# A change to a kernel

A Trainium2 kernel in Tile. Each change is traced through the code before it is run; then its result is given, and at the end why.

## The reference

~~~python
import numpy as np
import jax
import jax.numpy as jnp
def _softmax(x, axis=-1):
    return jax.nn.softmax(x, axis=axis)
def _gelu(x):
    return jax.nn.gelu(x, approximate=True)
def _silu(x):
    return jax.nn.silu(x)
def _sigmoid(x):
    return jax.nn.sigmoid(x)
def _layernorm(x, axis=-1, eps=1e-5):
    m = jnp.mean(x, axis=axis, keepdims=True)
    v = jnp.var(x, axis=axis, keepdims=True)
    return (x - m) / jnp.sqrt(v + eps)
def _scatter_add(tgt, idx, src, axis=0):
    return tgt.at[idx].add(src)
def _segment_sum(src, seg, n):
    return jax.ops.segment_sum(src, seg, n)
kernel_name = 'mk_adj_preln_d1_adj_1024_03d2e8'
def setup_inputs(seed: int = 0):
    np.random.seed(seed)
    _w = jnp.asarray
    def _rec_inputs():
        import jax
        import jax.numpy as jnp
        _gk = jax.random.key(seed)
        x = 7.22e-05 + 1 * jax.random.normal(jax.random.fold_in(_gk, 1), (3327, 1024), jnp.float32)
        _a = jax.random.bernoulli(jax.random.fold_in(_gk, 2), 0.00240457, (3327, 3327))
        _a = jnp.logical_or(_a, jnp.swapaxes(_a, -1, -2))
        _a = jnp.logical_or(_a, jnp.eye(3327, dtype=bool))
        adj = _a.astype(jnp.int32)
        return x, adj
    x, adj = _rec_inputs()
    def _L0_gnn_setup():
        import jax, jax.numpy as jnp
        import numpy as np
        N, D, O = (8192, 1024, 1024)
        key = jax.random.key(seed)
        ks = jax.random.split(key, 6)
        s = 1.0 / np.sqrt(D)
        x = jax.random.normal(ks[0], (N, D), dtype=jnp.float32)
        adj = jax.random.randint(ks[1], (N, N), 0, 2, dtype=jnp.int32)
        Wf = jax.random.normal(ks[2], (D, D), dtype=jnp.float32) * s
        Wg = jax.random.normal(ks[3], (D, D), dtype=jnp.float32) * s
        W = jax.random.normal(ks[4], (D, O), dtype=jnp.float32) * s
        bf = jnp.zeros((D,), dtype=jnp.float32)
        bg = jnp.zeros((D,), dtype=jnp.float32)
        bW = jnp.zeros((O,), dtype=jnp.float32)
        return {'x': x, 'adj': adj, 'Wf': Wf, 'bf': bf, 'Wg': Wg, 'bg': bg, 'W': W, 'bW': bW}
    _L0_gnn_all = _L0_gnn_setup()
    _L0_gnn_in = {k: v for k, v in _L0_gnn_all.items() if k in ('Wf', 'bf', 'Wg', 'bg', 'W', 'bW', )}
    del _L0_gnn_all
    return {
        "x": x,
        "adj": adj,
        "L0_gnn_Wf": _L0_gnn_in["Wf"],
        "L0_gnn_bf": _L0_gnn_in["bf"],
        "L0_gnn_Wg": _L0_gnn_in["Wg"],
        "L0_gnn_bg": _L0_gnn_in["bg"],
        "L0_gnn_W": _L0_gnn_in["W"],
        "L0_gnn_bW": _L0_gnn_in["bW"],
    }
def reference(x, adj, L0_gnn_Wf, L0_gnn_bf, L0_gnn_Wg, L0_gnn_bg, L0_gnn_W, L0_gnn_bW):
    import jax
    import jax.numpy as jnp
    def _L0_gnn_ref(x, adj, Wf, bf, Wg, bg, W, bW):
        import jax, jax.numpy as jnp
        import numpy as np
        N, D, O = (8192, 1024, 1024)
        NEG = jnp.float32(-9000000000000000.0)
        f = x @ Wf + bf
        g = x @ Wg + bg
        e = jax.nn.relu(f @ g.T)
        scores = jnp.where(adj > 0, e, NEG)
        attention = jax.nn.softmax(scores, axis=1)
        x_W = x @ W + bW
        return attention @ x_W
    h = jnp.maximum(_layernorm(x, axis=-1), 0.0)
    x = x + _L0_gnn_ref(h, adj, L0_gnn_Wf, L0_gnn_bf, L0_gnn_Wg, L0_gnn_bg, L0_gnn_W, L0_gnn_bW)
    return x
~~~

## The kernel

This version passes the check below.

~~~python
from contextlib import ExitStack
import concourse.bass as bass
import concourse.tile as tile
from concourse import mybir
from concourse.masks import make_identity, make_lower_triangular, make_upper_triangular
from concourse._compat import with_exitstack
FP = mybir.dt.float32
I32 = mybir.dt.int32
AF = mybir.ActivationFunctionType
ALU = mybir.AluOpType
AX = mybir.AxisListType
PSUM = bass.MemoryType.PSUM
DRAM = bass.MemoryType.DRAM
NEG = -9000000000000000.0
BIG = 3.0e38
EPS = 1e-5
BF = mybir.dt.bfloat16
SEG = 16
KM = 40
KL = 24
MORE = 2
NBIN = 48
CAPS = [37, 25, 23, 22, 21, 21, 20, 20, 19, 19, 18, 18, 17, 17, 17, 16, 16, 15, 15, 15, 14, 14, 13, 13, 12, 11]
ORDER = [24, *range(24), 25]
ONE_CHUNK = 16
AHEAD = 3
LAG = 4
@with_exitstack
def dense_path(
    ctx: ExitStack,
    tc: tile.TileContext,
    x: bass.AP,
    adj: bass.AP,
    Wf: bass.AP,
    bf: bass.AP,
    Wg: bass.AP,
    bg: bass.AP,
    W: bass.AP,
    bW: bass.AP,
    out: bass.AP,
):
    nc = tc.nc
    N, D = x.shape
    O = W.shape[1]
    P = 128
    CB = 512
    KD = D // P
    NT = (N + P - 1) // P
    NB = (N + CB - 1) // CB
    TPB = CB // P
    OH = O // CB
    R = 2
    def rows(t):
        return min(P, N - t * P)
    def cols(b):
        return min(CB, N - b * CB)
    const = ctx.enter_context(tc.tile_pool(name="const", bufs=1))
    big = ctx.enter_context(tc.tile_pool(name="big", bufs=1))
    dram = ctx.enter_context(tc.tile_pool(name="dram", bufs=1, space=DRAM))
    ident = const.tile([P, P], FP, name="ident")
    make_identity(nc, ident)
    eps = const.tile([P, 1], FP, name="eps")
    nc.gpsimd.memset(eps, EPS)
    bf_sb = const.tile([P, KD], FP, name="bf_sb")
    bg_sb = const.tile([P, KD], FP, name="bg_sb")
    T = [big.tile([P, KD, cols(b)], FP, name=f"T{b}") for b in range(NB)]
    xw_d = [dram.tile([rows(t), O], FP, name=f"xw_d{t}") for t in range(NT)]
    fT_d = [dram.tile([P, KD, rows(t)], FP, name=f"fT_d{t}") for t in range(NT)]
    with tc.tile_pool(name="weights", bufs=2) as wpool:
        def load_weight(w, name):
            w_sb = wpool.tile([P, KD, w.shape[1]], FP, tag="w", name=name)
            for k in range(KD):
                nc.gpsimd.dma_start(w_sb[:, k, :], w[k * P : (k + 1) * P, :])
            return w_sb
        with tc.tile_pool(name="ln", bufs=3) as ln, tc.tile_pool(name="lnc", bufs=1) as lnc, tc.tile_pool(
            name="p_tr", bufs=3, space=PSUM
        ) as p_tr, tc.tile_pool(name="p_xw", bufs=4, space=PSUM) as p_xw:
            bW_sb = lnc.tile([P, O], FP, name="bW_sb")
            def normed_T(t):
                n = rows(t)
                xt = ln.tile([P, D], FP, name="xt")
                nc.sync.dma_start(xt[:n], x[t * P : t * P + n, :])
                st = ln.tile([P, D // CB, 6], FP, name="st")
                for c in range(D // CB):
                    nc.vector.bn_stats(st[:n, c, :], xt[:n, c * CB : (c + 1) * CB])
                mv = ln.tile([P, 2], FP, name="mv")
                nc.vector.bn_aggr(mv[:n], st[:n])
                rstd = ln.tile([P, 1], FP, name="rstd")
                nc.scalar.activation(rstd[:n], mv[:n, 1:2], AF.Sqrt, bias=eps[:n])
                nc.vector.reciprocal(rstd[:n], rstd[:n])
                nc.vector.tensor_scalar(
                    xt[:n], xt[:n], mv[:n, 0:1], rstd[:n], op0=ALU.subtract, op1=ALU.mult
                )
                b, c0 = t // TPB, (t % TPB) * P
                for k0 in range(0, KD, 4):
                    ps = p_tr.tile([P, 4, P], FP, name="ps_tr")
                    for k in range(4):
                        nc.tensor.transpose(
                            ps[:, k, :n], xt[:n, (k0 + k) * P : (k0 + k + 1) * P], ident[:n, :n]
                        )
                    nc.scalar.activation(T[b][:, k0 : k0 + 4, c0 : c0 + n], ps[:, :, :n], AF.Relu)
            def xw_rows(t):
                n = rows(t)
                b, c0 = t // TPB, (t % TPB) * P
                xw = ln.tile([P, O], FP, name="xw")
                for o in range(OH):
                    ps = p_xw.tile([P, CB], FP, name="ps_xw")
                    for k in range(KD):
                        nc.tensor.matmul(
                            ps[:n],
                            T[b][:, k, c0 : c0 + n],
                            W_sb[:, k, o * CB : (o + 1) * CB],
                            start=(k == 0),
                            stop=(k == KD - 1),
                        )
                    nc.vector.tensor_add(
                        xw[:n, o * CB : (o + 1) * CB], ps[:n], bW_sb[:n, o * CB : (o + 1) * CB]
                    )
                nc.sync.dma_start(xw_d[t], xw[:n])
            W_sb = load_weight(W, "W_sb")
            nc.gpsimd.dma_start(bW_sb, bass.AP(tensor=bW.tensor, offset=bW.offset, ap=[[0, P], [1, O]]))
            nc.gpsimd.dma_start(bf_sb, bf.rearrange("(k p) -> p k", p=P))
            nc.gpsimd.dma_start(bg_sb, bg.rearrange("(k p) -> p k", p=P))
            Wf_sb = load_weight(Wf, "Wf_sb")
            normed_T(0)
            for t in range(NT):
                if t + 1 < NT:
                    normed_T(t + 1)
                xw_rows(t)
        with tc.tile_pool(name="stage", bufs=2) as stage, tc.tile_pool(
            name="p_fg", bufs=8, space=PSUM
        ) as p_fg:
            def project_T(b, w_sb, bias):
                n = cols(b)
                s = stage.tile([P, KD, CB], FP, name="s")
                for d in range(KD):
                    ps = p_fg.tile([P, CB], FP, name="ps_fg")
                    for k in range(KD):
                        nc.tensor.matmul(
                            ps[:, :n],
                            w_sb[:, k, d * P : (d + 1) * P],
                            T[b][:, k, :],
                            start=(k == 0),
                            stop=(k == KD - 1),
                        )
                    nc.scalar.activation(s[:, d, :n], ps[:, :n], AF.Identity, bias=bias[:, d : d + 1])
                return s
            for b in range(NB):
                s = project_T(b, Wf_sb, bf_sb)
                for t in range(b * TPB, min(NT, (b + 1) * TPB)):
                    c0 = (t % TPB) * P
                    nc.sync.dma_start(fT_d[t], s[:, :, c0 : c0 + rows(t)])
            Wg_sb = load_weight(Wg, "Wg_sb")
            for b in range(NB):
                s = project_T(b, Wg_sb, bg_sb)
                nc.vector.tensor_copy(T[b], s[:, :, : cols(b)])
    fpool = ctx.enter_context(tc.tile_pool(name="fT", bufs=2))
    spool = ctx.enter_context(tc.tile_pool(name="scores", bufs=2))
    ptpool = ctx.enter_context(tc.tile_pool(name="PT", bufs=1))
    apool = ctx.enter_context(tc.tile_pool(name="adj", bufs=3))
    mpool = ctx.enter_context(tc.tile_pool(name="limit", bufs=2))
    xwpool = ctx.enter_context(tc.tile_pool(name="xw", bufs=4))
    opool = ctx.enter_context(tc.tile_pool(name="res", bufs=2))
    small = ctx.enter_context(tc.tile_pool(name="small", bufs=4))
    p_s = ctx.enter_context(tc.tile_pool(name="p_s", bufs=2, space=PSUM))
    p_t = ctx.enter_context(tc.tile_pool(name="p_t", bufs=2, space=PSUM))
    p_o = ctx.enter_context(tc.tile_pool(name="p_o", bufs=1, space=PSUM))
    def attention(t):
        n = rows(t)
        fT = fpool.tile([P, KD, P], FP, name="fT")
        nc.sync.dma_start(fT[:, :, :n], fT_d[t])
        S = spool.tile([P, N], FP, name="S")
        mx = small.tile([P, NB], FP, name="mx")
        for b in range(NB):
            w = cols(b)
            a = apool.tile([P, CB], I32, name="a")
            nc.gpsimd.dma_start(a[:n, :w], adj[t * P : t * P + n, b * CB : b * CB + w])
            lim = mpool.tile([P, CB], FP, name="lim")
            nc.vector.tensor_scalar(lim[:n, :w], a[:n, :w], 0.0, BIG, op0=ALU.is_gt, op1=ALU.mult)
            nc.vector.tensor_scalar(lim[:n, :w], lim[:n, :w], NEG, None, op0=ALU.add)
            ps = p_s.tile([P, CB], FP, name="ps_s")
            for k in range(KD):
                nc.tensor.matmul(
                    ps[:n, :w], fT[:, k, :n], T[b][:, k, :], start=(k == 0), stop=(k == KD - 1)
                )
            sb = S[:n, b * CB : b * CB + w]
            nc.vector.scalar_tensor_tensor(sb, ps[:n, :w], 0.0, lim[:n, :w], op0=ALU.max, op1=ALU.min)
            nc.vector.tensor_reduce(mx[:n, b : b + 1], sb, AX.X, ALU.max)
        nmx = small.tile([P, 1], FP, name="nmx")
        nc.vector.tensor_reduce(nmx[:n], mx[:n], AX.X, ALU.max, negate=True)
        rs = small.tile([P, 1], FP, name="rs")
        nc.scalar.activation(S[:n], S[:n], AF.Exp, bias=nmx[:n], accum_out=rs[:n])
        nc.vector.reciprocal(rs[:n], rs[:n])
        return S, rs
    def transpose(t, S, PT):
        n = rows(t)
        c0 = (t % R) * P
        for g, j0 in enumerate(range(0, NT, 4)):
            js = range(j0, min(NT, j0 + 4))
            ps = p_t.tile([P, 4, P], FP, name="ps_t")
            for j in js:
                nc.tensor.transpose(
                    ps[: rows(j), j - j0, :n], S[:n, j * P : j * P + rows(j)], ident[:n, :n]
                )
            full = sum(rows(j) == P for j in js)
            for m, i0, i1 in ((P, 0, full), (rows(js[-1]), full, len(js))):
                if i1 > i0:
                    to, of = PT[:m, j0 + i0 : j0 + i1, c0 : c0 + n], ps[:m, i0:i1, :n]
                    if g % 2:
                        nc.scalar.copy(to, of)
                    else:
                        nc.vector.tensor_copy(to, of)
    def output(ts, PT, rss):
        acc = {
            (t, o): p_o.tile([P, CB], FP, name=f"acc{t % R}_{o}") for t in ts for o in range(OH)
        }
        for j in range(NT):
            m = rows(j)
            xw = xwpool.tile([P, O], FP, name="xw2")
            nc.sync.dma_start(xw[:m], xw_d[j])
            for t in ts:
                n = rows(t)
                c0 = (t % R) * P
                for o in range(OH):
                    nc.tensor.matmul(
                        acc[t, o][:n],
                        PT[:m, j, c0 : c0 + n],
                        xw[:m, o * CB : (o + 1) * CB],
                        start=(j == 0),
                        stop=(j == NT - 1),
                    )
        for t in ts:
            n = rows(t)
            r = opool.tile([P, O], FP, name="r")
            nc.gpsimd.dma_start(r[:n], x[t * P : t * P + n, :])
            for o in range(OH):
                ro = r[:n, o * CB : (o + 1) * CB]
                nc.vector.scalar_tensor_tensor(
                    ro, acc[t, o][:n], rss[t][:n], ro, op0=ALU.mult, op1=ALU.add
                )
            nc.gpsimd.dma_start(out[t * P : t * P + n, :], r[:n])
    S, rss = {}, {}
    PT = None
    for t in range(NT + 1):
        if t < NT:
            S[t], rss[t] = attention(t)
        if t:
            u = t - 1
            if u % R == 0:
                PT = ptpool.tile([P, NT, R * P], FP, name="PT")
            transpose(u, S[u], PT)
            if u % R == R - 1 or u == NT - 1:
                output(range(u - u % R, u + 1), PT, rss)
@with_exitstack
def edge_path(ctx: ExitStack, tc: tile.TileContext, x, adj, Wf, bf, Wg, bg, W, bW, out, flag):
    nc = tc.nc
    N, D = x.shape
    O = W.shape[1]
    P = 128
    CB = 512
    KD = D // P
    QB = 342
    QW = 3 * QB
    NT = (N + P - 1) // P
    OH = O // CB
    SW = -(-N // SEG)
    PW = KL + 1
    def rows(t):
        return min(P, N - t * P)
    def pieces(t):
        n = rows(t)
        m = n - n % 16
        return [(0, m), (m, n - m)] if 0 < m < n else [(0, n)]
    const = ctx.enter_context(tc.tile_pool(name="const", bufs=1))
    wts = ctx.enter_context(tc.tile_pool(name="wts", bufs=1))
    dram = ctx.enter_context(tc.tile_pool(name="dram", bufs=1, space=DRAM))
    hd = dram.tile([N, D], FP, name="hd")
    pd = dram.tile([N, PW], I32, name="pd")
    cd = dram.tile([N, SEG * 8], FP, name="cd")
    ident = const.tile([P, P], FP, name="ident")
    make_identity(nc, ident)
    iotak = const.tile([P, KM], FP, name="iotak")
    nc.gpsimd.iota(iotak, pattern=[[1, KM]], base=0, channel_multiplier=0, allow_small_or_imprecise_dtypes=True)
    bads = const.tile([P, 3], FP, name="bads")
    nc.gpsimd.memset(bads, 0.0)
    perm = const.tile([P, NT], I32, name="perm")
    final = const.tile([P, 1], I32, name="final")
    A_sb = wts.tile([P, KD, QW], FP, name="A_sb")
    vb = wts.tile([P, QW], FP, name="vb")
    with ExitStack() as part1:
        pool1 = lambda name, bufs, **kw: part1.enter_context(tc.tile_pool(name=name, bufs=bufs, **kw))
        c1 = pool1("c1", 1)
        wrow = pool1("wrow", 2)
        wT = pool1("wT", 2)
        ln = pool1("ln", 6)
        lnj = pool1("lnj", 1)
        kpool = pool1("key", 5)
        cpool = pool1("cand", 2)
        candp = pool1("candp", 4)
        p_tr = pool1("p_tr", 2, space=PSUM)
        p_mm = pool1("p_mm", 4, space=PSUM)
        p_c = pool1("p_c", 1, space=PSUM)
        eps = c1.tile([P, 1], FP, name="eps")
        nc.gpsimd.memset(eps, EPS)
        HW = SEG // 2 * SW
        iotaj = c1.tile([P, HW], FP, name="iotaj")
        nc.gpsimd.iota(iotaj, pattern=[[1, HW]], base=1, channel_multiplier=0, allow_small_or_imprecise_dtypes=True)
        iotap = c1.tile([P, P], FP, name="iotap")
        nc.gpsimd.iota(iotap, pattern=[[1, P]], base=0, channel_multiplier=0, allow_small_or_imprecise_dtypes=True)
        held = p_c.tile([P, NBIN + KL + SEG * 8], FP, name="held")
        iotad, lst, pos = held[:, :NBIN], held[:, NBIN : NBIN + KL], held[:, NBIN + KL :]
        nc.vector.tensor_copy(iotad, iotap[:, :NBIN])
        part = c1.tile([P, 1], FP, name="part_no")
        nc.gpsimd.iota(part, pattern=[[0, 1]], base=0, channel_multiplier=1, allow_small_or_imprecise_dtypes=True)
        tri = c1.tile([P, P], BF, name="tri")
        make_upper_triangular(nc, tri, val=1.0, diag=False)
        low = c1.tile([P, P], BF, name="low")
        make_lower_triangular(nc, low, val=1.0, diag=True)
        onesd = c1.tile([P, NBIN], FP, name="onesd")
        nc.gpsimd.memset(onesd, 1.0)
        pay = c1.tile([P, NT, PW], I32, name="pay")
        deg = pay.bitcast(FP)[:, :, KL]
        half = c1.tile([P, 1], FP, name="half")
        cnt = c1.tile([P, NT], FP, name="cnt")
        rp = c1.tile([P, NT], FP, name="rp")
        oh = c1.tile([P, NT, NBIN], BF, name="oh")
        nc.gpsimd.memset(deg, 1.0)
        nc.gpsimd.memset(cnt, 1.0)
        nc.gpsimd.memset(rp, float(P * 2 * NT))
        nc.gpsimd.memset(oh[:, NT - 1, :], 0.0)
        pre = p_c.tile([P, NBIN], FP, name="pre")
        rs, xs, stats, cands = {}, {}, {}, {}
        def load(t):
            n = rows(t)
            r = rs[t] = kpool.tile([P, N], FP, name="r")
            xt = xs[t] = ln.tile([P, D], FP, name="xt")
            for b, m in pieces(t):
                nc.sync.dma_start(r.bitcast(I32)[b : b + m], adj[t * P + b : t * P + b + m, :])
            for b, m in pieces(t):
                nc.sync.dma_start(xt[b : b + m], x[t * P + b : t * P + b + m, :])
        def degrees(t):
            n, r = rows(t), rs[t]
            a = r.bitcast(I32)
            for i, (b, e) in enumerate([(0, HW), (HW, N)] if t >= NT - 2 else [(0, N)]):
                to = deg[:n, t : t + 1] if not i else half[:n]
                nc.scalar.activation(r[:n, b:e], a[:n, b:e], AF.Sign, accum_out=to)
                if i:
                    nc.scalar.activation(deg[:n, t : t + 1], deg[:n, t : t + 1], AF.Identity, bias=half[:n])
        def keys(t):
            n, r = rows(t), rs[t]
            for b, e in ((0, HW), (HW, N)):
                nc.gpsimd.tensor_mul(r[:n, b:e], r[:n, b:e], iotaj[:n, : e - b])
        def measured(t):
            n, xt = rows(t), xs[t]
            stats[t] = ln.tile([P, 1], FP, name="nmr"), ln.tile([P, 1], FP, name="rstd")
            if t % 2:
                st = lnj.tile([P, D // CB, 6], FP, name="st")
                for c in range(D // CB):
                    nc.vector.bn_stats(st[:n, c, :], xt[:n, c * CB : (c + 1) * CB])
                xs[t, 0] = mv = ln.tile([P, 2], FP, name="mv")
                nc.vector.bn_aggr(mv[:n], st[:n])
        def rooted(t):
            n, xt = rows(t), xs[t]
            nmr, rstd = stats[t]
            if t % 2:
                mv = xs[t, 0]
                nc.scalar.activation(nmr[:n], mv[:n, 0:1], AF.Copy, scale=-1.0)
                nc.scalar.activation(rstd[:n], mv[:n, 1:2], AF.Sqrt, bias=eps[:n])
            else:
                sums = lnj.tile([P, 2], FP, name="sums")
                j = lnj.tile([P, D], BF, name="lnj")
                nc.scalar.activation(j[:n], xt[:n], AF.Copy, accum_out=sums[:n, 0:1])
                nc.scalar.activation(nmr[:n], sums[:n, 0:1], AF.Copy, scale=-1.0 / D)
                j = lnj.tile([P, D], BF, name="lnj")
                nc.scalar.activation(j[:n], xt[:n], AF.Square, bias=nmr[:n], accum_out=sums[:n, 1:2])
                nc.scalar.activation(rstd[:n], sums[:n, 1:2], AF.Sqrt, bias=eps[:n], scale=1.0 / D)
        def inverted(t):
            rstd = stats[t][1]
            nc.vector.reciprocal(rstd[: rows(t)], rstd[: rows(t)])
        def scaled(t):
            n, xt = rows(t), xs[t]
            nmr, rstd = stats[t]
            nc.scalar.activation(nmr[:n], nmr[:n], AF.Copy, scale=rstd[:n])
            nc.scalar.activation(xt[:n], xt[:n], AF.Relu, bias=nmr[:n], scale=rstd[:n])
            for b, m in pieces(t):
                nc.scalar.dma_start(hd[t * P + b : t * P + b + m, :], xt[b : b + m])
        def left(t):
            for b, m in pieces(t):
                nc.scalar.dma_start(cd[t * P + b : t * P + b + m, :], cands[t][b : b + m])
        def edges(t):
            n, r = rows(t), rs[t]
            cand = cands[t] = candp.tile([P, SEG * 8], FP, name="cand")
            for s in range(SEG):
                nc.vector.max(cand[:n, s * 8 : s * 8 + 8], r[:n, s * SW : min(N, (s + 1) * SW)])
            nc.vector.tensor_scalar(
                pos[:n], cand[:n], 0.0, None, op0=ALU.is_gt, op1=ALU.add, accum_out=cnt[:n, t : t + 1]
            )
            upper = slice(SEG // 2 * 8, None)
            nc.vector.scalar_tensor_tensor(
                cand[:n, upper], pos[:n, upper], float(HW), cand[:n, upper], op0=ALU.mult, op1=ALU.add
            )
            for i in range(0, KL, 8):
                nc.vector.max(lst[:n, i : i + 8], cand[:n])
                if i + 8 < KL:
                    nc.vector.match_replace(cand[:n], lst[:n, i : i + 8], cand[:n], 0.0)
            nc.vector.tensor_scalar(pay[:n, t, :KL], lst[:n], 1.0, -1.0, op0=ALU.max, op1=ALU.add)
            nc.vector.tensor_scalar(oh[:n, t, :], iotad[:n], deg[:n, t : t + 1], None, op0=ALU.is_equal)
        def counted(t):
            n = rows(t)
            nc.tensor.matmul(pre, tri, oh[:, t, :], start=(t == 0), stop=False, skip_group_check=True)
            hit = cpool.tile([P, NBIN], FP, name="hit")
            nc.vector.scalar_tensor_tensor(
                hit[:n], pre[:n], 1.0, oh[:n, t, :], op0=ALU.mult, op1=ALU.mult, accum_out=rp[:n, t : t + 1]
            )
            nc.tensor.matmul(pre, low, oh[:, t, :], start=False, stop=(t == NT - 1), skip_group_check=True)
        def store_lists(t0, t1):
            full = min(t1, N // P)
            if full > t0:
                nc.scalar.dma_start(
                    pd[t0 * P : full * P, :].rearrange("(t p) k -> p t k", p=P), pay[:, t0:full, :]
                )
            if t1 > full:
                for b, m in pieces(full):
                    nc.scalar.dma_start(pd[full * P + b : full * P + b + m, :], pay[b : b + m, full, :])
        WgT = c1.tile([P, KD, QW], FP, name="WgT")
        bfT = c1.tile([P, KD], FP, name="bfT")
        bgT = c1.tile([P, KD], FP, name="bgT")
        nc.gpsimd.memset(WgT[:, :, D:], 0.0)
        nc.gpsimd.dma_start(bfT, bf.rearrange("(k p) -> p k", p=P))
        nc.gpsimd.dma_start(bgT, bg.rearrange("(k p) -> p k", p=P))
        nc.gpsimd.tensor_copy(WgT[:, :, D], bgT)
        emptied = []
        def empty(which):
            for e in [e for e in emptied if which(e)]:
                emptied.remove(e)
                e[2]()
        def transposed(t, to, wr):
            for g in range(0, KD, 4):
                ps = p_tr.tile([P, 4, P], FP, name="ps_tr")
                for k in range(4):
                    nc.tensor.transpose(ps[:, k, :], wr[:, (g + k) * P : (g + k + 1) * P], ident)
                emptied.append((t, to, lambda g=g, ps=ps: nc.scalar.copy(to[:, g : g + 4, :], ps)))
        def making_A():
            WfTs = {}
            def load_Wf(t, c):
                WfTs[c] = WfT = wT.tile([P, KD, P], FP, name="WfT")
                if c == KD:
                    nc.scalar.copy(WfT, bfT[:, :, None].to_broadcast([P, KD, P]))
                    return
                wr = wrow.tile([P, D], FP, name="wr")
                nc.sync.dma_start(wr, Wf[c * P : (c + 1) * P, :])
                transposed(t, WfT, wr)
            def product(t, c, o):
                empty(lambda e: e[1] is WfTs[c])
                ps = p_mm.tile([P, CB], FP, name="ps_A")
                for k in range(KD):
                    nc.tensor.matmul(
                        ps[:, :QB], WfTs[c][:, k, :], WgT[:, k, o : o + QB], start=(k == 0), stop=(k == KD - 1)
                    )
                to = A_sb[:, c, o : o + QB] if c < KD else vb[:, o : o + QB]
                emptied.append((t + 1, ps, lambda: nc.scalar.copy(to, ps[:, :QB])))
            load_Wf((yield), 0)
            for c in range(KD + 1):
                product((yield), c, 0)
                product((yield), c, QB)
                if c < KD:
                    load_Wf((yield), c + 1)
                product((yield), c, 2 * QB)
        making, steps = making_A(), 0
        next(making)
        NSTEP, T0, T1 = 4 * (KD + 1), KD // 2, NT - 1
        for i in range(NT + 3):
            empty(lambda e: e[0] < i)
            if i < NT:
                load(i)
                if i < T0:
                    for c in (2 * i, 2 * i + 1):
                        wr = wrow.tile([P, D], FP, name="wr")
                        nc.sync.dma_start(wr, Wg[c * P : (c + 1) * P, :])
                        transposed(i, WgT[:, :, c * P : (c + 1) * P], wr)
                degrees(i)
                keys(i)
                measured(i)
            late = NT - 2
            if i - 3 < late and i >= 3:
                scaled(i - 3)
            if i >= NT:
                for t in range(late, NT) if i == NT else ():
                    inverted(t)
                    scaled(t)
            if i < NT and (i % 2 == 0 or i >= late):
                rooted(i)
            if i and (i - 1) % 2 and i - 1 < late:
                rooted(i - 1)
            if i and i <= NT:
                edges(i - 1)
                if i - 1 < late:
                    inverted(i - 1)
            if i >= 3:
                left(i - 3)
            if i > LAG and i <= NT:
                counted(i - 1 - LAG)
            if i >= 7 and i % 4 == 3:
                store_lists(i - 7, i - 3)
            while T0 <= i < T1 and steps * (T1 - T0) < NSTEP * (i + 1 - T0):
                try:
                    making.send(i)
                except StopIteration:
                    pass
                steps += 1
        for t in range(NT - LAG, NT):
            counted(t)
        store_lists(24, NT)
        caps = c1.tile([P, NT], FP, name="caps")
        for i, cap in enumerate(CAPS):
            nc.gpsimd.memset(caps[:, i : i + 1], float(cap))
        incl = c1.tile([P, NBIN], FP, name="incl")
        nc.vector.tensor_tensor_scan(incl, onesd, pre, 0.0, op0=ALU.mult, op1=ALU.add)
        nc.vector.tensor_scalar(incl, incl, -1.0, float(N), op0=ALU.mult, op1=ALU.add)
        above = kpool.tile([P, N], FP, name="r")[:, : NT * NBIN].rearrange("p (t d) -> p t d", d=NBIN)
        nc.vector.tensor_mul(above, oh, incl[:, None, :].to_broadcast([P, NT, NBIN]))
        rank = c1.tile([P, NT], FP, name="rank")
        nc.vector.tensor_reduce(rank, above, AX.X, ALU.add)
        ranki = c1.tile([P, NT], I32, name="ranki")
        nc.vector.tensor_add(ranki, rank, rp)
        lo = c1.tile([P, NT], I32, name="lo")
        nc.vector.tensor_scalar(lo, ranki, P - 1, None, op0=ALU.bitwise_and)
        hi = c1.tile([P, NT], I32, name="hi")
        nc.vector.tensor_scalar(hi, ranki, 7, None, op0=ALU.logical_shift_right)
        ohp = kpool.tile([P, N], FP, name="r").bitcast(BF)[:, : NT * P].rearrange("p (t d) -> p t d", d=P)
        nc.vector.tensor_tensor(
            ohp, lo[:, :, None].to_broadcast([P, NT, P]), iotap[:, None, :].to_broadcast([P, NT, P]), op=ALU.is_equal
        )
        ohs = c1.tile([P, NT, NT], BF, name="ohs")
        nc.vector.tensor_tensor(
            ohs, hi[:, :, None].to_broadcast([P, NT, NT]), iotap[:, None, :NT].to_broadcast([P, NT, NT]), op=ALU.is_equal
        )
        place = c1.tile([P, NT, 2, NT], BF, name="place")
        nc.vector.tensor_tensor(
            place[:, :, 0, :], ohs, iotap[:, :NT, None].to_broadcast([P, NT, NT]), op=ALU.mult
        )
        nc.vector.tensor_scalar(place[:, :, 1, :], ohs, part, None, op0=ALU.mult)
        ps = p_mm.tile([P, CB], FP, name="ps_A")
        for t in range(NT):
            nc.tensor.matmul(
                ps[:, : 2 * NT], ohp[:, t, :], place[:, t, :, :].rearrange("p a s -> p (a s)"),
                start=(t == 0), stop=(t == NT - 1),
            )
        tens = c1.tile([P, NT], FP, name="tens")
        nc.vector.tensor_copy(tens, ps[:, NT : 2 * NT])
        nc.vector.scalar_tensor_tensor(tens, ps[:, :NT], float(P), tens, op0=ALU.mult, op1=ALU.add)
        nc.vector.tensor_scalar(perm, tens, float(N - 1), None, op0=ALU.min)
        over = c1.tile([P, 1], FP, name="over")
        nc.vector.tensor_scalar(over, part, float(rows(NT - 1)), float(N), op0=ALU.is_ge, op1=ALU.mult)
        nc.vector.tensor_tensor(final, perm[:, NT - 1 : NT], over, op=ALU.add)
        ne = c1.tile([P, NT], FP, name="ne")
        nc.vector.tensor_tensor(ne, deg, cnt, op=ALU.not_equal)
        nc.vector.tensor_reduce(bads[:, 0:1], ne, AX.X, ALU.max)
        nc.vector.tensor_scalar(ne, deg, 1.0, None, op0=ALU.is_lt)
        nc.vector.tensor_reduce(bads[:, 1:2], ne, AX.X, ALU.max)
        slots = c1.tile([P, NT, NT], BF, name="slots")
        nc.vector.tensor_tensor(slots, ohs, caps[:, None, :].to_broadcast([P, NT, NT]), op=ALU.mult)
        has = c1.tile([P, NT], FP, name="has")
        nc.vector.tensor_reduce(has, slots, AX.X, ALU.add)
        nc.vector.scalar_tensor_tensor(ne, has, 1.0, deg, op0=ALU.max, op1=ALU.is_lt)
        nc.vector.tensor_reduce(bads[:, 2:3], ne, AX.X, ALU.max)
    W_sb = ctx.enter_context(tc.tile_pool(name="W", bufs=1)).tile([P, KD, O], FP, name="W_sb")
    nc.sync.dma_start(W_sb, W.rearrange("(k p) o -> p k o", p=P))
    bWb = ctx.enter_context(tc.tile_pool(name="bW", bufs=1)).tile([P, O], FP, name="bWb")
    nc.sync.dma_start(bWb, bW[None, :].to_broadcast([P, O]))
    psp = ctx.enter_context(tc.tile_pool(name="ps", bufs=2))
    gpool = ctx.enter_context(tc.tile_pool(name="G", bufs=25))
    mpool = ctx.enter_context(tc.tile_pool(name="more", bufs=1))
    hpool = ctx.enter_context(tc.tile_pool(name="hp", bufs=1))
    qpool = ctx.enter_context(tc.tile_pool(name="q", bufs=2))
    hTpool = ctx.enter_context(tc.tile_pool(name="hT", bufs=1))
    yTpool = ctx.enter_context(tc.tile_pool(name="yT", bufs=1))
    xpool = ctx.enter_context(tc.tile_pool(name="xp", bufs=2))
    jpool = ctx.enter_context(tc.tile_pool(name="junk", bufs=1))
    small = ctx.enter_context(tc.tile_pool(name="small", bufs=2))
    p_q = ctx.enter_context(tc.tile_pool(name="p_q", bufs=2, space=PSUM))
    p_t = ctx.enter_context(tc.tile_pool(name="p_t", bufs=2, space=PSUM))
    p_y = ctx.enter_context(tc.tile_pool(name="p_y", bufs=1, space=PSUM))
    p_o = ctx.enter_context(tc.tile_pool(name="p_o", bufs=2, space=PSUM))
    def gather(to, table, idx, **kw):
        return nc.gpsimd.indirect_dma_start(
            out=to,
            out_offset=None,
            in_=table,
            in_offset=bass.IndirectOffsetOnAxis(ap=idx, axis=0),
            **kw,
        )
    def transposed2(to, of):
        for g in range(0, KD, 4):
            ps = p_t.tile([P, 4, P], FP, name="ps_t")
            for k in range(4):
                nc.tensor.transpose(ps[:, k, :], of[:, (g + k) * P : (g + k + 1) * P], ident)
            nc.scalar.copy(to[:, g : g + 4, :], ps)
    st = {}
    banks = {}
    def filled(pool, name, row, w, at):
        ps = pool.tile([P, CB], FP, name=name)
        if at < 2:
            nc.tensor.matmul(ps, ident, A_sb[:, 0, :CB], start=True, stop=True)
        o = at * w % row.shape[1]
        nc.scalar.copy(ps[:, :w], row[:, o : o + w])
        banks[name, at] = ps
    for at in range(2):
        filled(p_q, "ps_q", vb, QB, at)
        filled(p_o, "ps_o", bWb, CB, at)
    def prepare(s):
        e = st[s] = {}
        pi = psp.tile([P, PW], I32, name="pi")
        gather(pi, pd[:, :], perm[:, s : s + 1])
        hp = gpool.tile([P, D], FP, name="G") if s == ORDER[1] else hpool.tile([P, D], FP, name="hp")
        gather(hp, hd[:, :], perm[:, s : s + 1])
        hT = hTpool.tile([P, KD, P], FP, name="hT")
        transposed2(hT, hp)
        q = e["q"] = qpool.tile([P, QW], FP, name="q")
        for i, o in enumerate(range(0, QW, QB)):
            at = 3 * ORDER.index(s) + i
            ps = banks.pop(("ps_q", at))
            for k in range(KD):
                nc.tensor.matmul(
                    ps[:, :QB], hT[:, k, :], A_sb[:, k, o : o + QB], start=False, stop=(k == KD - 1),
                    skip_group_check=True,
                )
            nc.scalar.copy(q[:, o : o + QB], ps[:, :QB])
            if at + 2 < 3 * NT:
                filled(p_q, "ps_q", vb, QB, at + 2)
        df = pi.bitcast(FP)[:, KL : KL + 1]
        mask = e["mask"] = small.tile([P, KM], FP, name="mask")
        nc.vector.tensor_scalar(mask, iotak, df, NEG, op0=ALU.is_ge, op1=ALU.mult)
        e["sc"] = small.tile([P, KM], FP, name="sc")
        if s == NT - 1:
            e["x"] = gpool.tile([P, O], FP, name="G")
            gather(e["x"], x[:, :], perm[:, s : s + 1])
        e["edges"] = [pi[:, k : k + 1] for k in range(KL)]
        if s >= MORE:
            return
        ct = xpool.tile([P, O], FP, name="res")[:, : SEG * 8]
        gather(ct, cd[:, :], perm[:, s : s + 1])
        found = mpool.tile([P, KM - KL + 8], FP, name="found")
        for i in range(0, KM - KL + 8, 8):
            nc.vector.max(found[:, i : i + 8], ct)
            if i < KM - KL:
                nc.vector.match_replace(ct, found[:, i : i + 8], ct, 0.0)
        more = mpool.tile([P, KM - KL], I32, name="more")
        nc.vector.tensor_scalar(more, found[:, 8:], 1.0, -1.0, op0=ALU.max, op1=ALU.add)
        e["edges"] += [more[:, k : k + 1] for k in range(KM - KL)]
    G = {}
    def dot(s, k):
        e = st[s]
        g = G[s, k] = gpool.tile([P, D], FP, name="G")
        st["gathered"] = gather(g, hd[:, :], e["edges"][k])
        junk = jpool.tile([P, D], BF, name="junk")
        nc.vector.tensor_tensor_reduce(
            junk, g, e["q"][:, :D], 1.0, e["q"][:, D : D + 1], op0=ALU.mult, op1=ALU.add,
            accum_out=e["sc"][:, k : k + 1],
        )
    def dots_of_first(s, cap):
        e = st[s]
        for k in range(cap):
            G[s, k] = gpool.tile([P, D], FP, name="G")
            st["gathered"] = gather(G[s, k], hd[:, :], e["edges"][k])
        sums = mpool.tile([P, 3, cap], FP, name="sums")
        for i, o in enumerate(range(0, D, QB)):
            w = min(QB, D - o)
            for k in range(cap):
                junk = jpool.tile([P, D], BF, name="junk")
                nc.vector.tensor_tensor_reduce(
                    junk[:, :w], G[s, k][:, o : o + w], e["q"][:, o : o + w], 1.0,
                    e["q"][:, D : D + 1] if o + w == D else 0.0, op0=ALU.mult, op1=ALU.add,
                    accum_out=sums[:, i, k : k + 1],
                )
        nc.vector.tensor_reduce(e["sc"][:, :cap], sums.rearrange("p c k -> p k c"), AX.X, ALU.add)
    def softmax(s, k0, k1, last):
        e = st[s]
        sc = e["sc"][:, k0:k1]
        nc.vector.scalar_tensor_tensor(sc, sc, 0.0, e["mask"][:, k0:k1], op0=ALU.max, op1=ALU.add)
        nm = small.tile([P, 1], FP, name="nm")
        nc.vector.tensor_reduce(nm, sc, AX.X, ALU.max, negate=True)
        if k0:
            nc.vector.tensor_tensor(nm, nm, e["nm"], op=ALU.min)
        l = small.tile([P, 1], FP, name="l")
        nc.scalar.activation(sc, sc, AF.Exp, bias=nm, accum_out=l)
        if k0:
            al = small.tile([P, 1], FP, name="al")
            nc.scalar.activation(al, e["nm"], AF.Exp, bias=nm, scale=-1.0)
            nc.vector.scalar_tensor_tensor(l, e["l"], al, l, op0=ALU.mult, op1=ALU.add)
        if last:
            rs = small.tile([P, 1], FP, name="rs")
            nc.vector.reciprocal(rs, l)
            if k0:
                nc.vector.tensor_tensor(al, al, rs, op=ALU.mult)
            nc.vector.tensor_scalar(sc, sc, rs, None, op0=ALU.mult)
        if k0:
            nc.scalar.activation(e["y"], e["y"], AF.Copy, scale=al)
        e["nm"], e["l"] = nm, l
    def on_tensor(s, k0, k1):
        m = min(max(0, CAPS[s] - 12), k1 - k0 - 2) if s != ORDER[0] else (k1 - k0) // 2
        ks = range(max(k0, 1), k1)
        return [k for i, k in enumerate(ks) if (i + 1) * m // len(ks) > i * m // len(ks)]
    def sum_transposed(e, g, first, last):
        if first:
            e["yT"] = p_y.tile([P, KD, P], FP, name="yT_ps")
        for c in range(KD):
            nc.tensor.matmul(
                e["yT"][:, c, :], g[:, c * P : (c + 1) * P], ident, is_transpose=True,
                start=(first and c % 4 == 0), stop=(last and c % 4 == 3), skip_group_check=True,
            )
    def combine(s, k0, k1, last):
        e = st[s]
        if not k0:
            e["y"] = G[s, 0]
        y = e["y"]
        e["first"] = True
        pe = on_tensor(s, k0, k1) if last else []
        for k in range(k0, k1):
            p = e["sc"][:, k : k + 1]
            g = G[s, k]
            if k in pe:
                nc.scalar.activation(g, g, AF.Copy, scale=p)
                sum_transposed(e, g, e["first"], False)
                e["first"] = False
            elif k == 0:
                nc.scalar.activation(y, y, AF.Copy, scale=p)
            else:
                nc.vector.scalar_tensor_tensor(y, g, p, y, op0=ALU.mult, op1=ALU.add)
    def project(s):
        e = st[s]
        yT = yTpool.tile([P, KD, P], FP, name="yT")
        sum_transposed(e, e["y"], e["first"], True)
        for g in range(0, KD, 4):
            nc.scalar.copy(yT[:, g : g + 4, :], e["yT"][:, g : g + 4, :])
        r = e["r"] = xpool.tile([P, O], FP, name="res")
        for o in range(OH):
            at = OH * ORDER.index(s) + o
            ps = banks.pop(("ps_o", at))
            for k in range(KD):
                nc.tensor.matmul(
                    ps, yT[:, k, :], W_sb[:, k, o * CB : (o + 1) * CB], start=False, stop=(k == KD - 1),
                    skip_group_check=True,
                )
            if s == NT - 1:
                nc.vector.tensor_tensor(
                    r[:, o * CB : (o + 1) * CB], ps, e["x"][:, o * CB : (o + 1) * CB], op=ALU.add
                )
                continue
            nc.scalar.copy(r[:, o * CB : (o + 1) * CB], ps)
            if at + 2 < OH * NT:
                filled(p_o, "ps_o", bWb, CB, at + 2)
        if s < NT - 1:
            gather(r, x[:, :], perm[:, s : s + 1], compute_op=ALU.add)
    def finish(s):
        with tc.issue_after(st["gathered"].ins):
            ins = nc.gpsimd.indirect_dma_start(
                out=out[:, :],
                out_offset=bass.IndirectOffsetOnAxis(ap=perm[:, s : s + 1] if s < N // P else final, axis=0),
                in_=st[s]["r"],
                in_offset=None,
                bounds_check=None if s < N // P else N - 1,
                oob_is_err=s < N // P,
            )
        tc.declare_no_dep(ins.ins, group="results", reason="other rows")
        tc.add_to_no_dep_group("results", ins.ins)
    def failed():
        worst = small.tile([P, 1], FP, name="bad")
        nc.vector.tensor_reduce(worst, bads, AX.X, ALU.max)
        onesf = small.tile([P, 1], FP, name="onesf")
        nc.vector.memset(onesf, 1.0)
        ps = p_t.tile([P, 4, P], FP, name="ps_t")[:, 0, :]
        nc.tensor.matmul(ps[0:1, 0:1], worst, onesf, start=True, stop=True)
        nc.vector.tensor_copy(flag[0:1, 0:1], ps[0:1, 0:1])
        return nc.values_load(flag[0:1, 0:1], min_val=0, max_val=1 << 20)
    units = []
    for s in ORDER:
        cap = CAPS[s]
        half = (cap + 1) // 2
        units += [(s, 0, half), (s, half, cap)] if cap > ONE_CHUNK else [(s, 0, cap)]
    done = set()
    def dots(s, ks):
        for k in ks:
            if (s, k) not in done:
                done.add((s, k))
                dot(s, k)
    prepare(ORDER[0])
    prepare(ORDER[1])
    dots_of_first(ORDER[0], CAPS[ORDER[0]])
    done.update((ORDER[0], k) for k in range(CAPS[ORDER[0]]))
    for i, (s, k0, k1) in enumerate(units):
        last = k1 == CAPS[s]
        at = ORDER.index(s)
        dots(s, range(k0, k1))
        softmax(s, k0, k1, last)
        if i + 1 < len(units):
            s2, a, b = units[i + 1]
            dots(s2, range(a, min(b, a + AHEAD)))
        if last and at:
            finish(ORDER[at - 1])
        combine(s, k0, k1, last)
        if last:
            project(s)
            if at + 2 < NT:
                prepare(ORDER[at + 2])
            if at + 2 == NT - 1:
                bad = failed()
    finish(ORDER[-1])
    return bad
def kernel_body(tc: tile.TileContext, x, adj, Wf, bf, Wg, bg, W, bW, out):
    nc = tc.nc
    with tc.tile_pool(name="flag", bufs=1) as fpool:
        flag = fpool.tile([1, 1], I32, name="flag")
        bad = edge_path(tc, x, adj, Wf, bf, Wg, bg, W, bW, out, flag)
        with tc.If(bad > 0):
            dense_path(tc, x, adj, Wf, bf, Wg, bg, W, bW, out)
_INS = [
    "x", "adj", "L0_gnn_Wf", "L0_gnn_bf", "L0_gnn_Wg", "L0_gnn_bg", "L0_gnn_W", "L0_gnn_bW",
]
def kernel(**inputs):
    import numpy as _np
    import concourse.bacc as _bacc
    import concourse.tile as _tile
    from concourse import mybir as _mybir
    from concourse.bass_utils import run_bass_kernel_spmd as _run
    nc = _bacc.Bacc("TRN2", target_bir_lowering=False, num_devices=1)
    arrays, args = {}, []
    for name in _INS:
        a = _np.ascontiguousarray(inputs[name])
        arrays[f"in_{name}_dram"] = a
        args.append(nc.dram_tensor(f"in_{name}_dram", a.shape, _mybir.dt.from_np(a.dtype), kind="ExternalInput").ap())
    x = arrays["in_x_dram"]
    args.append(nc.dram_tensor("out_0_dram", x.shape, _mybir.dt.from_np(x.dtype), kind="ExternalOutput").ap())
    with _tile.TileContext(nc) as tc:
        kernel_body(tc, *args)
    r = _run(nc, [arrays], core_ids=[0])
    return r.results[0]["out_0_dram"]
~~~

## The check

Each version is built for the chip and then run in the instruction-level simulator with its race detector on. The run must end, and the outputs must be finite and agree with the reference within bounds. A version can fail by a data race, a semaphore race, a deadlock, NaN or inf, wrong values, a read of memory that it has not written, or a refusal by the build. The simulator fills memory that was never written with NaN and refuses most reads of bytes that still belong to an earlier tile. Tile gives a tile its slot at its first write; tiles of one tag take their slots in the order in which the code first writes them, while other ready work may be reordered; a deadlock over slots is found when the kernel is built.

## Change 1, to the kernel above

~~~diff
--- before.py
+++ after.py
@@ -468,16 +468,15 @@
                 product((yield), c, 2 * QB)
         making, steps = making_A(), 0
         next(making)
-        NSTEP, T0, T1 = 4 * (KD + 1), KD // 2, NT - 1
+        NSTEP, T0, T1 = 4 * (KD + 1), KD, NT + 2
         for i in range(NT + 3):
             empty(lambda e: e[0] < i)
             if i < NT:
                 load(i)
-                if i < T0:
-                    for c in (2 * i, 2 * i + 1):
-                        wr = wrow.tile([P, D], FP, name="wr")
-                        nc.sync.dma_start(wr, Wg[c * P : (c + 1) * P, :])
-                        transposed(i, WgT[:, :, c * P : (c + 1) * P], wr)
+                if i < KD:
+                    wr = wrow.tile([P, D], FP, name="wr")
+                    nc.sync.dma_start(wr, Wg[i * P : (i + 1) * P, :])
+                    transposed(i, WgT[:, :, i * P : (i + 1) * P], wr)
                 degrees(i)
                 keys(i)
                 measured(i)
~~~

### Trace

1. The hunks.
- `T0, T1` go from `KD // 2, NT - 1` to `KD, NT + 2`. This moves the trips in which `making.send(i)` runs, and so touches `wT`, `wrow`, `p_tr` and `p_mm` tiles, `A_sb`, `vb` and the `emptied` list.
- The Wg load goes from two 128-row chunks per trip for `i < T0` to one chunk per trip for `i < KD`. It touches `wr`, `WgT` and `ps_tr`.

2. Constants. N = 3327, so NT = 26 and rows(25) = 127. KD = 8, QB = 342, QW = 1026. The window was i in 4..24 and is now `8 <= i < 28`. The loop is `range(NT + 3)`, i = 0..28, so the whole new window is inside it.

3. Is every WgT chunk still loaded? For i = 0..7 the row slice is `Wg[i * P : (i + 1) * P, :]`, and the target columns are `i * P : (i + 1) * P`. That covers 0..1023. Column 1024 comes from `tensor_copy(WgT[:, :, D], bgT)` and column 1025 from the memset of `WgT[:, :, D:]`. Complete.

4. Do the copies into WgT precede the first product? Chunk 7 is queued in `emptied` with t = 7. At i = 8, `empty(lambda e: e[0] < i)` emits it before the while loop sends anything. All of WgT is written in program order before `product` reads it.

5. Does `wr` or `ps_tr` rotation get tighter? A trip now makes one `wr` and two `ps_tr` tiles, against two and four before. Both copies are emitted at the start of the next trip. With `p_tr` at 2 slots the pressure falls. From i = 8 on, only `load_Wf` uses the tags. Closed.

6. Does the generator get all its steps? The sends are 9 `load_Wf` and 27 `product`, so 36 = NSTEP. The condition is `steps * 20 < 36 * (i - 7)`.
- i = 8: 36, so steps 0 and 20 pass, giving 2 steps: load_Wf(0) and product(0, 0).
- i = 17: bound 360, total 18.
- i = 26: bound 684, total 35.
- i = 27: bound 720, total 36, one step.
The last send raises StopIteration after its product, and this is caught. All products are issued.

7. Does each product find its WfT filled? `product` begins with `empty(lambda e: e[1] is WfTs[c])`, which emits the pending transposed copies of that WfT. For c = 8 the WfT is written directly from `bfT`. Closed.

8. Is each product's result copied out? The entry is `emptied.append((t + 1, ps, lambda: nc.scalar.copy(to, ps[:, :QB])))`, and it is released only by `e[0] < i` at the head of a trip; the other `empty` matches WfT tiles and never a ps.
- Step 35 is `product(8, QB)`, sent with t = 26, key 27. At i = 28, 27 < 28 holds and it is emitted.
- Step 36 is `product(8, 2 * QB)`, sent with t = 27, key 28. At i = 28, 28 < 28 is false. No trip 29 exists.
Formerly the last step ran at i = 24 with key 25, and was emitted at i = 26.

9. Is there any later flush? After the loop come `counted(t)`, `store_lists(24, NT)` and the rank work. None calls `empty`, and `emptied` is not touched again. So the copy whose target is `vb[:, 684:1026]` is never issued.

10. Who else writes those bytes? `vb` is named only as the target in `product` and as a source in `filled(p_q, "ps_q", vb, QB, at)`. Columns 0..683 are written by steps 33 and 35; columns 684..1025 by nothing. The `wts` pool opens at the start of the edge path and stays open, after only `flag` and `const`, so no earlier tile leaves data there.

11. Who reads them? `prepare(ORDER[0])` calls `filled` at at + 2 = 2, so o = 2 * 342 % 1026 = 684, and `nc.scalar.copy(ps[:, :w], row[:, o : o + w])` reads `vb[:, 684:1026]`. This is unconditional and recurs for every s. The bytes hold the NaN fill. The matmuls with `start=False` would add to it, and `q` columns 684..1024 would be NaN, the bias column D included.

12. Other places. The uncopied `ps_A` tile has only its matmuls as accessors, so it can be released and the later `ps_A` tile for ranks still gets one of 4 slots. `left(25)` at i = 28 and `scaled` at i = 26 keep their places. No cycle over slots appears.

13. Weighing. The missing drain of the final product is certain on every schedule. It first shows as a ScalarE read of never-written SBUF; NaN in `q` and the raw scores is its consequence. The forecast is a failure by a read of memory never written, with a NaN report as the neighbouring possibility.

Verdict before the run: it reads memory that it has not written, or goes out of bounds (chance of passing: 3 in 100).

### Result

The version read memory that it had not written, or went out of bounds.

~~~text
RuntimeError: Attempt to read data for sbuf tensor vb_82 (id: 13) accessed memory that's uninitialized
~~~

## Trying a fix

Steps 8 and 9 hold: `vb_82` in the message is the tile `vb`, whose columns 684 to 1025 lose their copy, because `T1 = NT + 2` gives the final product key 28 and no later trip exists. A flush after the loop supplies it and keeps the new window.

~~~diff
--- before.py
+++ after.py
@@ -508,4 +508,5 @@
                     pass
                 steps += 1
+        empty(lambda e: True)
         for t in range(NT - LAG, NT):
             counted(t)
~~~

The flush issues the one entry left, the copy into `vb[:, 684:1026]`, before `filled` reads it and before the rank code takes its `ps_A` tile. At most two products fall in a trip and their copies come two trips later, so four `p_mm` slots suffice. `wT`, `wrow` and `p_tr` demand no more slots than before. What remains is a scheduling effect of the later window, which looks unlikely. Chance of passing: 93 in 100.

The patched version passed the check.

The run confirms that one flush after the loop lets the version pass; the patched version was not run on a chip. The patch cures the fault: the last product's copy is issued, no order is added beyond it, and the later window stays whole. Setting `T1` to `NT + 1` would also mend it by the code, at the price of one trip of the window: the last key would be 27, released at i = 28. That was not run.

## Why change 1 failed

The deciding rule is that unwritten bytes may as a rule not be read; it comes from the check, while the missing write follows from the code. The message names no reader: the likely one is `nc.scalar.copy(ps[:, :w], row[:, o : o + w])` for at = 2. Before the change, `T1 = NT - 1` put the last send at i = 24 with key 25, released at i = 26. A chip would be harmed too (not run): leftover SBUF bytes would enter `q` and hence the scores.

The trace in hindsight. The forecast was right, by the true cause. Step 8 decided it, with step 9 finding no later flush.

Step 10 is false in "Columns 0..683 are written by steps 33 and 35". One opening load and four sends for each c below 8 make 33 sends, so send 33 is `product(7, 2 * QB)` into `A_sb`, and columns 0..683 come from sends 34 and 35.

The result settles step 13's doubt between an unwritten read and a NaN report, and bears out step 12 on slots: a deadlock over slots is found at the build, and this version was built and ran as far as that read. No step rested on left-out lines.

To carry over. When a loop window for deferred work is moved later, compute the release key of the last queued item and compare it with the last trip that flushes; if the key is not below it, look for a flush after the loop.
